# A change to a kernel

A Trainium2 kernel in raw Bass. Each change is traced through the code before it is run; then its result is given, and at the end why.

## The inputs

From the reference program:

~~~python
kernel_name = 'mk_hybrid_d1_jaxref_r8_95f911'
~~~

The reference program's inputs, by name, type and shape:

~~~text
L0_attn_a_x: float32 [2, 1024, 128]
L0_attn_a_W_kv_down: float32 [128, 128]
L0_attn_a_W_k_up: float32 [128, 128]
L0_attn_a_W_v_up: float32 [128, 128]
L0_attn_a_W_q: float32 [128, 128]
L0_attn_a_W_q_rope: float32 [128, 32]
L0_attn_a_W_k_rope: float32 [128, 32]
L0_attn_a_W_o: float32 [128, 128]
L0_attn_b_qkv_weights: float32 [128, 384]
L0_ffn_router_w: float32 [8, 128]
L0_ffn_w1: float32 [8, 128, 512]
L0_ffn_b1: float32 [8, 512]
L0_ffn_w2: float32 [8, 512, 128]
L0_ffn_b2: float32 [8, 128]
~~~

## The kernel

This version passes the check below. Parts that the changes do not touch are left out, as marked.

~~~python
from contextlib import ExitStack
import concourse.bass as bass
import numpy as np
from concourse import mybir
ALU = mybir.AluOpType
ACT = mybir.ActivationFunctionType
AX = mybir.AxisListType
F32 = mybir.dt.float32
BF16 = mybir.dt.bfloat16
I32 = mybir.dt.int32
P = 128
B, T, D = 2, 1024, 128
NT = B * T // P
NH, HD, DR = 16, 8, 32
CH = 512
NCH = B * T // CH
TPC = CH // P
NE, HID = 8, 512
HB = HID // P
CAPACITY = max(1, int(T * 2.0 / NE) + 1)
EPS = 1e-5
GH = 4
NG = NH // GH
GROUPS = B * NG
VW = 32
QSLOTS = {"a": (0, 0, 1, 1, 0, 2), "b": (0, 0, 1, 1, 0, 2, 1, 2, 2)}
KSLOTS = {"a": (0, 1, 0, 1, 2, 0), "b": (0, 1, 0, 1, 2, 0, 2, 1, 2)}
MSLOTS = {"a": 3, "b": 9}
NEG = -1.0e30
PAIRS = [(c, k) for c in range(T // CH) for k in range(0, TPC * (c + 1), 2)]
UNITS = len(PAIRS) * GH
PIECES = [[(0, 0, P, 0), (2, 0, 3 * P, P)], [(1, 0, 2 * P, 0), (5, CH, 2 * P, 2 * P)], [(3, 0, CH, 0)],
          [(4, 0, CH, 0)], [(4, CH, P, 0), (6, CH, 3 * P, P)], [(5, 0, CH, 0)], [(6, 0, CH, 0)],
          [(7, 0, CH, 0)], [(7, CH, CH, 0)]]
# ... lines 35 to 40 stand in the diff
def pair_tiles(pair):
    c, k0 = PAIRS[pair]
    out, col = [], 0
    for k in (k0, k0 + 1):
        first = max(0, k * P - c * CH)
        out.append((k, first, CH - first, col, k // TPC == c))
        col += CH - first
    return out, col
def chainer(engine, semaphore):
    count = [0]
    def link(instruction):
        count[0] += 1
        instruction.then_inc(semaphore, 1)
        engine.wait_ge(semaphore, count[0])
    return link
def first_signals(engine, semaphores):
    for semaphore in semaphores:
        engine.nop().then_inc(semaphore, 1)
def constants(nc, ctx, m, a):
    sem = lambda name: ctx.enter_context(nc.semaphore(name))
    zeroed, made, loaded, copied = sem("c_zeroed"), sem("c_made"), sem("c_loaded"), sem("c_copied")
    turned = sem("c_turned")
    with ExitStack() as local:
        sb = lambda name, shape, dt: local.enter_context(nc.sbuf_tensor(name, shape, dt))
        peers = sb("peers_f", [P, 2, P], F32)
        rw = sb("rw_rows", [NE, D], F32)
        b1 = sb("b1_rows", [NE * HB, P], F32)
        small = local.enter_context(nc.psum_tensor("c_turn", [P, CH], F32))
        with nc.Block() as block:
            @block.sync
            def _(sp):
                for c in range(NCH):
                    sp.dma_start(m.x[:, c * TPC:(c + 1) * TPC, :],
                                 a["x"].rearrange("b (t p) d -> p (b t) d", p=P)[:, c * TPC:(c + 1) * TPC, :]
                                 ).then_inc(loaded, 16)
                sp.dma_start(peers[:, :, :], a["peers"].rearrange("k p n -> p k n")).then_inc(loaded, 16)
                sp.dma_start(rw[:, :], a["router_w"]).then_inc(loaded, 16)
                sp.dma_start(b1[:, :], a["b1"].rearrange("e (j p) -> (e j) p", p=P)).then_inc(loaded, 16)
                sp.wait_ge(loaded, 16 * (NCH + 3))
            @block.gpsimd
            def _(pool):
                for t in (m.ident, m.ident_b, m.mask_st, m.mask_s):
                    pool.memset(t[:, :], 0.0).then_inc(zeroed, 1)
                pool.wait_ge(zeroed, 4)
                for t in (m.ident, m.ident_b):
                    pool.affine_select(out=t[:, :], in_=t[:, :], compare_op=ALU.not_equal, fill=1.0, base=0,
                                       pattern=[[-1, P]], channel_multiplier=1).then_inc(made, 1)
                pool.affine_select(out=m.mask_st[:, :], in_=m.mask_st[:, :], compare_op=ALU.is_ge, fill=NEG,
                                   base=0, pattern=[[1, P]], channel_multiplier=-1).then_inc(made, 1)
                pool.affine_select(out=m.mask_s[:, :], in_=m.mask_s[:, :], compare_op=ALU.is_ge, fill=NEG,
                                   base=0, pattern=[[-1, P]], channel_multiplier=1).then_inc(made, 1)
            @block.scalar
            def _(act):
                W = [(m.w_kv, a["W_kv_down"]), (m.w_k, a["W_k_up"]), (m.w_v, a["W_v_up"]), (m.w_q, a["W_q"]),
                     (m.w_o, a["W_o"]), (m.w_qkv, a["qkv"]), (m.tab, a["rope"].rearrange("k p t -> p k t")),
                     (m.tile_of, a["tile_of"])]
                for dst, src in W:
                    act.dma_start(dst[:], src).then_inc(m.weights_in, 16)
                for i, src in enumerate((a["W_q_rope"], a["W_k_rope"])):
                    act.dma_start(m.w_rope[:, i, 0, :], src).then_inc(m.weights_in, 16)
                    act.dma_start(m.w_rope[:, i, 1, :].rearrange("p (s r) -> p s r", s=2)[:, 0, :],
# ... lines 102 to 110 stand in the diff
                pe.wait_ge(made, 4)
                pe.transpose(small[:, 0:NE], rw[:, :], m.ident[0:NE, 0:NE]).then_inc(turned, 1)
                pe.transpose(small[:, P:P + NE * HB], b1[:, :], m.ident[0:NE * HB, 0:NE * HB]).then_inc(turned, 1)
            @block.vector
            def _(dve):
                dve.wait_ge(loaded, 16 * (NCH + 3))
                dve.tensor_copy(m.peers[:, :, :], peers[:, :, :]).then_inc(copied, 1)
                dve.wait_ge(turned, 2)
                dve.tensor_copy(m.rw_t[:, :], small[:, 0:NE]).then_inc(copied, 1)
                dve.tensor_copy(m.b1_t[:, :], small[:, P:P + NE * HB]).then_inc(copied, 1)
def norm_dve(nc, dve, m, s, st, mv, sc):
    for t in range(NT):
        dve.bn_stats(st[:, t, :], m.x[:, t, :]).then_inc(s.stats, 1)
    for t in range(NT):
        dve.wait_ge(s.stats, t + 1)
        dve.bn_aggr(mv[:, t, :], st[:, t, :]).then_inc(s.stats2, 1)
    dve.wait_ge(s.stats2, NT)
    link = chainer(dve, s.norm_chain)
    var, root, r, u = sc[:, 0, :], sc[:, 1, :], sc[:, 2, :], sc[:, 3, :]
    dve.tensor_scalar(var, mv[:, :, 1], EPS, None, ALU.add).then_inc(s.var_ready, 1)
    dve.wait_ge(s.root_ready, 1)
    link(dve.reciprocal(r, root))
    link(dve.tensor_tensor(u, r, r, ALU.mult))
    link(dve.tensor_tensor(u, u, var, ALU.mult))
    link(dve.tensor_scalar(u, u, -0.5, 1.5, ALU.mult, ALU.add))
    link(dve.tensor_tensor(r, r, u, ALU.mult))
    for t in range(NT):
        dve.tensor_scalar(m.xn[:, t, :], m.x[:, t, :], mv[:, t, 0:1], sc[:, 2, t:t + 1],
                          ALU.subtract, ALU.mult).then_inc(s.xn_ready, 1)
def norm_act_root(nc, act, s, sc):
    act.wait_ge(s.var_ready, 1)
    act.activation(sc[:, 1, :], sc[:, 0, :], ACT.Sqrt).then_inc(s.root_ready, 1)
class NormSemaphores:
    def __init__(self, sem):
        self.stats, self.stats2, self.norm_chain = sem("stats"), sem("stats2"), sem("norm_chain")
        self.var_ready, self.root_ready, self.xn_ready = sem("var_ready"), sem("root_ready"), sem("xn_ready")
class Memory:
    pass
def project(nc, ctx, m, a, kind):
    k = f"p{kind}"
    sem = lambda name: ctx.enter_context(nc.semaphore(f"{k}_{name}"))
    s = NormSemaphores(sem)
    turned, xt_ready, xt_free = sem("turned"), sem("xt_ready"), sem("xt_free")
    mm, ckv_ready, copied, split = sem("mm"), sem("ckv_ready"), sem("copied"), sem("split")
    chain, stored, first, ones_set = sem("chain"), sem("stored"), sem("first"), sem("ones_set")
    latent = kind == "a"
    with ExitStack() as local:
        sb = lambda name, shape, dt: local.enter_context(nc.sbuf_tensor(f"{k}_{name}", shape, dt))
        ps = lambda name, shape: local.enter_context(nc.psum_tensor(f"{k}_{name}", shape, F32))
        st, mv, sc = sb("st", [P, NT, 6], F32), sb("mv", [P, NT, 2], F32), sb("sc", [P, 4, NT], F32)
        xn_ps = ps("xn_ps", [P, 2, CH])
        one_ps, q_ps, k_ps, v_ps = ps("c_ps", [P, CH]), ps("q_ps", [P, CH]), ps("k_ps", [P, CH]), ps("v_ps", [P, CH])
        ckv = sb("ckv", [P, CH], F32)
        res = sb("res", [P, CH], F32)
        if latent:
            r_ps = ps("r_ps", [2 * DR, 2, CH])
            rot = sb("rot", [2 * DR, 2, CH], F32)
        parts = {"q": m.q_parts, "k": m.k_parts}
        n_mm = 5 if latent else 3
        def store(eng, name, b):
            for i in range(3):
                eng.dma_start(m.scratch[name][b * NG:(b + 1) * NG, i, :, :],
                              parts[name][:, i, b * T:(b + 1) * T]).then_inc(stored, 16)
        with nc.Block() as block:
            @block.vector
            def _(dve):
                norm_dve(nc, dve, m, s, st, mv, sc)
                link = chainer(dve, chain)
                def split_rest(src, dst, perm=None):
                    rows = src.shape[0]
                    shape = (lambda ap: ap.rearrange("p (s b) -> p b s", b=HD)) if perm else (lambda ap: ap)
                    left = res[0:rows, :].rearrange("p (b s) -> p b s", b=HD) if perm else res[0:rows, :]
                    link(dve.tensor_tensor(left, shape(src), dst[0], ALU.subtract))
                    link(dve.tensor_copy(dst[1], left))
                    link(dve.tensor_tensor(dst[2], left, dst[1], ALU.subtract))
                for c in range(NCH):
                    b, tok = c * CH // T, slice(c * CH, (c + 1) * CH)
                    dve.wait_ge(first, 2 * c + 1)
                    split_rest(q_ps[:, :], [m.q_parts[:, i, tok] for i in range(3)])
                    dve.wait_ge(first, 2 * c + 2)
# ... lines 191 to 201 left out
            def _(act):
                norm_act_root(nc, act, s, sc)
                for c in range(NCH):
                    tok = slice(c * CH, (c + 1) * CH)
                    act.wait_ge(turned, c + 1)
                    act.activation(m.xt[:, tok], xn_ps[:, c % 2, :], ACT.Copy).then_inc(xt_ready, 1)
                    base = n_mm * c
                    if latent:
                        act.wait_ge(mm, base + 1)
                        act.activation(ckv[:, :], one_ps[:, :], ACT.Copy).then_inc(ckv_ready, 1)
                        base += 1
                    act.wait_ge(mm, base + 1)
                    act.activation(m.q_parts[:, 0, tok], q_ps[:, :], ACT.Copy).then_inc(first, 1)
                    act.wait_ge(mm, base + 2)
                    if latent:
                        act.activation(k_dst(m, kind, c, 0), k_ps[:, :], ACT.Copy).then_inc(first, 1)
                    else:
                        act.activation(k_dst(m, kind, c, 0), k_ps[:, :].rearrange("p (s b) -> p b s", b=HD),
                                       ACT.Copy).then_inc(first, 1)
                    act.wait_ge(mm, n_mm * (c + 1))
                    act.activation(m.v[:, c * TPC:(c + 1) * TPC, :],
                                   v_ps[:, :].rearrange("p (t n) -> p t n", t=TPC), ACT.Copy).then_inc(copied, 1)
            @block.tensor
            def _(pe):
                for c in range(NCH):
# ... lines 227 to 251 left out
                    else:
                        pe.matmul(q_ps[:, :], m.w_qkv[:, 0:D], xt, start=True, stop=True).then_inc(mm, 1)
                        pe.matmul(k_ps[:, :], m.w_qkv[:, D:2 * D], xt, start=True, stop=True).then_inc(mm, 1)
                        for i in range(TPC):
                            last = pe.matmul(v_ps[:, i * P:(i + 1) * P], m.xt[:, c * CH + i * P:c * CH + (i + 1) * P],
                                             m.w_qkv[:, 2 * D:3 * D], start=True, stop=True)
# ... lines 258 to 282 left out
def attention(nc, ctx, m, kind):
    k = f"t{kind}"
    latent = kind == "a"
    sem = lambda name: ctx.enter_context(nc.semaphore(f"{k}_{name}"))
# ... lines 287 to 298 left out
    st_ready, exp_done, pv_done = sem("st_ready"), sem("exp_done"), sem("pv_done")
    mx_ready, mx_done = sem("mx_ready"), sem("mx_done")
    m_parts_ready, m_turned, m_copied, m_chain = sem("m_parts_ready"), sem("m_turned"), sem("m_copied"), sem("m_chain")
    o_copied, o_turned, o_done, o_chain = sem("o_copied"), sem("o_turned"), sem("o_done"), sem("o_chain")
    with ExitStack() as local:
        sb = lambda name, shape, dt: local.enter_context(nc.sbuf_tensor(f"{k}_{name}", shape, dt))
        ps = lambda name, shape, dt=F32: local.enter_context(nc.psum_tensor(f"{k}_{name}", shape, dt))
# ... lines 306 to 313 left out
        mrow = [sb(f"mrow_{i}", [P, GH, QT + QT // 2], F32) for i in range(2)]
        mleft = sb("mleft", [P, GH, QT], F32)
        mparts = sb("mparts", [P, 3, GH, QT], BF16)
        mt = sb("mt", [3 * GH * T // P, P], BF16)
        ot = sb("ot", [P, CH], F32)
# ... lines 319 to 321 left out
        o_ps = ps("o_ps", [P, CH])
# ... lines 323 to 327 left out
        pair = lambda n, p: 1 + n * len(PAIRS) + p
        piece = lambda n, v: 1 + n * GP + v
        chunk = lambda n, c: 1 + n * (T // CH) + c
# ... lines 331 to 336 left out
        with nc.Block() as block:
            @block.sync
            def _(sp):
# ... lines 340 to 354 left out
                def rope_rows(par, b, which):
                    for side, r0 in (("q", 0), ("k", DR)):
                        slots = QSLOT if side == "q" else KSLOT
                        if which == "m":
                            t = qm if side == "q" else km
                            for i in range(MSLOT):
                                src = m.r_parts[r0:r0 + DR, slots[i], bass.ds(b * T, T)]
                                sp.dma_start(t[par][DR * i:DR * (i + 1), :, :],
                                             src.rearrange("p (o t) -> p o t", o=1).to_broadcast([DR, GH, T])
                                             ).then_inc(opm_in[par], 16)
                        else:
                            t, tr = (q2, qr) if side == "q" else (k2, kr)
                            for i in range(NSLOT):
# ... lines 368 to 370 left out
                                else:
                                    sp.dma_start(t[par][DR * (i - 4):DR * (i - 3), :, :],
                                                 src.rearrange("p (o t) -> p o t", o=1).to_broadcast([DR, GH, T])
# ... lines 374 to 383 left out
                if latent:
                    rope_rows(0, 0, "2")
                sp.wait_ge(m_copied, 1)
                m_rows(0)
                def body(n, par, ahead1, ahead2):
                    if ahead1:
                        sp.wait_ge(st_ready, unit(n, 0))
                        load_2(n + 1, 1 - par)
                        if latent:
                            rope_rows(1 - par, batch_of(n + 1), "2")
                    if ahead2:
                        sp.wait_ge(mx_ready, piece(n + 1, 0))
                        load_m(n + 2, par)
                        if latent:
                            rope_rows(par, batch_of(n + 2), "m")
                    if ahead1:
                        sp.wait_ge(m_copied, n + 2)
                        m_rows(1 - par)
                def batch_of(n):
                    return n // NG if isinstance(n, int) else n // NG
                loop(sp, body)
            @block.gpsimd
            def _(pool):
                def copy_v(n, par, b, g):
                    pool.tensor_copy(vg[par][:, :, :, 0:HD],
                                     m.v[:, bass.ds(b * (T // P), T // P), bass.ds(g * GH * HD, GH * HD)]
                                     .rearrange("p t (h d) -> p t h d", h=GH)).then_inc(v_ready, 1)
                copy_v(0, 0, 0, 0)
                def body(n, par, ahead1, ahead2):
                    if ahead1:
                        pool.wait_ge(pv_done, pair(n, 0))
                        copy_v(n + 1, 1 - par, (n + 1) // NG, (n + 1) % NG)
                loop(pool, body)
            @block.tensor
            def _(pe):
                def max_piece(n, par, v):
                    h, pc = divmod(v, len(PIECES))
                    if v == 0:
                        pe.wait_ge(opm_in[par], (n // 2 + 1) * 16 * n_loadsm)
                    if not (isinstance(n, int) and n == 0 and v < 2):
                        pe.wait_ge(mx_done, piece(n, v - 1))
                    for q, k0, w, col in PIECES[pc]:
                        diagonal = k0 + w == (q + 1) * P
                        last = pe.matmul(mx[:, v % 2, col:col + w], qm[par][0:KM, h, q * P:(q + 1) * P],
                                         km[par][0:KM, h, k0:k0 + w], start=True, stop=not diagonal,
                                         skip_group_check=True)
                        if diagonal:
                            last = pe.matmul(mx[:, v % 2, col + w - P:col + w], m.ident_b[:, :], m.mask_s[:, :],
                                             start=False, stop=True, skip_group_check=True)
                    last.then_inc(mx_ready, 1)
                def score_unit(n, par, v):
                    p, h = divmod(v, GH)
                    if v == 0:
                        pe.wait_ge(op2_in[par], (n // 2 + 1) * 16 * n_loads2)
                        pe.wait_ge(m_in[par], (n // 2 + 1) * 16 * 3)
                    if not (isinstance(n, int) and n == 0 and v < 2):
                        pe.wait_ge(exp_done, unit(n, v - 1))
                    for key, q0, w, col, diagonal in pair_tiles(p)[0]:
                        q = slice(PAIRS[p][0] * CH + q0, PAIRS[p][0] * CH + q0 + w)
                        out = st[v % 2][:, col:col + w]
                        if latent:
                            pe.matmul(out, kr[par][:, key * P:(key + 1) * P], qr[par][:, q],
                                      start=True, stop=False, skip_group_check=True)
                        last = pe.matmul(out, k2[par][0:K2, h, key * P:(key + 1) * P], q2[par][0:K2, h, q],
                                         start=not latent, stop=not diagonal, skip_group_check=True)
                        if diagonal:
                            last = pe.matmul(st[v % 2][:, col:col + P], m.ident_b[:, :], m.mask_st[:, :],
                                             start=False, stop=True, skip_group_check=True)
                    last.then_inc(st_ready, 1)
                def values(n, par, p):
                    pe.wait_ge(exp_done, unit(n, (p + 1) * GH))
                    if p == 0:
                        pe.wait_ge(v_ready, n + 1)
                    if PAIRS[p][1] == 0:
                        pe.wait_ge(o_copied, chunk(n, PAIRS[p][0]))
                    for key, q0, w, col, diagonal in pair_tiles(p)[0]:
                        for h in range(GH):
                            last = pe.matmul(o_ps[VW * h:VW * (h + 1), q0:CH], vg[par][:, key, h, :],
                                             pt[p % 2][:, h, col:col + w], start=(key == 0),
                                             stop=(key == TPC * (PAIRS[p][0] + 1) - 1), skip_group_check=True)
# ... lines 464 to 469 stand in the diff
                def turn_m(n):
                    pe.wait_ge(m_parts_ready, n + 1)
                    pe.transpose(m_turn_ap(), mparts[:, :, :, :].rearrange("p a h q -> p (a h q)"),
                                 m.ident_b[:, :]).then_inc(m_turned, 1)
                first_signals(pe, (st_ready, pv_done, mx_ready, o_turned))
                for v in range(GP):
                    max_piece(0, 0, v)
                turn_m(0)
                for v in range(GP // 2):
                    max_piece(1, 1, v)
                for v in range(2):
                    score_unit(0, 0, v)
                def body(n, par, ahead1, ahead2):
                    for p in range(len(PAIRS)):
                        for h in range(GH):
                            v = p * GH + h
                            if v >= 2:
                                score_unit(n, par, v)
                            for x in unit_pieces(v):
                                if v < HALF and ahead1:
                                    max_piece(n + 1, 1 - par, x)
                                if v >= HALF and ahead2:
                                    max_piece(n + 2, par, x)
                            if p and h == 1:
                                values(n, par, p - 1)
# ... lines 495 to 502 stand in the diff
                    values(n, par, len(PAIRS) - 1)
                    if ahead1:
                        score_unit(n + 1, 1 - par, 1)
                        pe.wait_ge(m_copied, n + 2)
                    turn_out(n, 1)
# ... lines 508 to 513 stand in the diff
                            v = p * GH + h
                            cols = pair_tiles(p)[1]
                            act.wait_ge(st_ready, unit(n, v + 1))
                            if h == 0:
# ... lines 518 to 524 stand in the diff
                def take_max(n, par, v):
                    h, pc = divmod(v, len(PIECES))
                    dve.wait_ge(mx_ready, piece(n, v + 1))
                    for q, k0, w, col in PIECES[pc]:
                        at = q if k0 == 0 else q + QT // 2
# ... lines 530 to 561 stand in the diff
                    dve.reciprocal(rsum[:, :, :], turned[:, :, :, HD]).then_inc(o_chain, 1)
                    dve.wait_ge(o_chain, n * 2 + c + 1)
                    for h in range(GH):
                        dst = m.attn[:, bass.ds(b * (T // P) + c * TPC, TPC), bass.ds((g * GH + h) * HD, HD)]
# ... lines 566 to 575 stand in the diff
                def body(n, par, ahead1, ahead2):
                    b, g = n // NG, n % NG
                    for p in range(len(PAIRS)):
                        for h in range(GH):
                            v = p * GH + h
                            for x in unit_pieces(v):
                                if v < HALF and ahead1:
# ... lines 583 to 597 stand in the diff
    sem = lambda name: ctx.enter_context(nc.semaphore(f"o_{name}"))
    turned, copied, mm, added = sem("turned"), sem("copied"), sem("mm"), sem("added")
    with ExitStack() as local:
        t_ps = local.enter_context(nc.psum_tensor("o_t", [P, 2, CH], F32))
        y_ps = local.enter_context(nc.psum_tensor("o_y", [P, 2, CH], F32))
        with nc.Block() as block:
            @block.tensor
            def _(pe):
                for c in range(NCH):
                    if c >= 2:
                        pe.wait_ge(copied, c - 1)
                    for i in range(TPC):
                        last = pe.transpose(t_ps[:, c % 2, i * P:(i + 1) * P], m.attn[:, c * TPC + i, :], m.ident[:, :])
                    last.then_inc(turned, 1)
                    pe.wait_ge(copied, c + 1)
                    if c >= 2:
                        pe.wait_ge(added, c - 1)
                    for i in range(TPC):
                        last = pe.matmul(y_ps[:, c % 2, i * P:(i + 1) * P],
                                         m.xt[:, c * CH + i * P:c * CH + (i + 1) * P], m.w_o[:, :],
                                         start=True, stop=True)
                    last.then_inc(mm, 1)
            @block.scalar
            def _(act):
                for c in range(NCH):
                    act.wait_ge(turned, c + 1)
                    act.activation(m.xt[:, c * CH:(c + 1) * CH], t_ps[:, c % 2, :], ACT.Copy).then_inc(copied, 1)
            @block.vector
            def _(dve):
                for c in range(NCH):
                    dve.wait_ge(mm, c + 1)
                    xc = m.x[:, c * TPC:(c + 1) * TPC, :].rearrange("p t n -> p (t n)")
                    dve.tensor_tensor(xc, xc, y_ps[:, c % 2, :], ALU.add).then_inc(added, 1)
def add_heads(nc, ctx, m):
    added = ctx.enter_context(nc.semaphore("h_added"))
    with nc.Block() as block:
        @block.vector
        def _(dve):
            for c in range(NCH):
                xc, hc = (t[:, c * TPC:(c + 1) * TPC, :] for t in (m.x, m.attn))
                dve.tensor_tensor(xc, xc, hc, ALU.add).then_inc(added, 1)
def route(nc, ctx, m, a, k):
    sem = lambda name: ctx.enter_context(nc.semaphore(f"r{k}_{name}"))
    s = NormSemaphores(sem)
    turned, xt_ready, logits_ready = sem("turned"), sem("xt_ready"), sem("logits_ready")
    chain, shifted, exp_done, score_ready, t_turned = sem("chain"), sem("shifted"), sem("exp_done"), sem("score_ready"), sem("t_turned")
    count_ready, total_ready, gate_ready, g_turned, gate_copied = sem("count_ready"), sem("total_ready"), sem("gate_ready"), sem("g_turned"), sem("gate_copied")
    bias_rows, bias_mm, bias_added = sem("bias_rows"), sem("bias_mm"), sem("bias_added")
    BITS = range(29, -1, -1)
    with ExitStack() as local:
        sb = lambda name, shape, dt=F32: local.enter_context(nc.sbuf_tensor(f"r{k}_{name}", shape, dt))
        ps = lambda name, shape: local.enter_context(nc.psum_tensor(f"r{k}_{name}", shape, F32))
        st, mv, sc = sb("st", [P, NT, 6]), sb("mv", [P, NT, 2]), sb("sc", [P, 4, NT])
        xn_ps, l_ps, t_ps, c_ps = ps("xn_ps", [P, 2, CH]), ps("l_ps", [P, NT * NE]), ps("t_ps", [P, CH]), ps("c_ps", [P, 8])
        b_ps = ps("b_ps", [P, 2, CH])
        peak, e, total, score = sb("peak", [P, NT]), sb("e", [P, NT, NE]), sb("total", [P, NT]), sb("score", [P, NT, NE])
        rows = sb("rows", [P, P])
        trial = sb("trial", [P, 1], I32)
        drop = sb("drop", [P, 1], I32)
        above, count, totals = sb("above", [P, P]), sb("count", [P, 2], BF16), sb("totals", [P, 2])
        tied, order, need, take = sb("tied", [P, P]), sb("order", [P, P]), sb("need", [P, 1]), sb("take", [P, P])
        gate_rows = sb("gate_rows", [P, P])
        b2_sel = sb("b2_sel", [P, 4, D])
        n_count = len(BITS) + 1
        with nc.Block() as block:
            @block.vector
            def _(dve):
                norm_dve(nc, dve, m, s, st, mv, sc)
                link = chainer(dve, chain)
                for r in range(4):
                    link(dve.tensor_scalar(b2_sel[:, r, :], m.b2_rep[:, :], m.tile_of[:, r:r + 1], None, ALU.mult))
                dve.memset(trial[:, :], 1 << BITS[0]).then_inc(bias_rows, 1)
                dve.wait_ge(logits_ready, 1)
                l = l_ps[:, :].rearrange("p (t e) -> p t e", e=NE)
                each = lambda ap: ap.rearrange("p (t o) -> p t o", o=1).to_broadcast([P, NT, NE])
                link(dve.tensor_reduce(peak[:, :], l, AX.X, ALU.max))
                dve.tensor_tensor(e[:, :, :], l, each(peak[:, :]), ALU.subtract).then_inc(shifted, 1)
                dve.wait_ge(exp_done, 1)
                link(dve.tensor_reduce(total[:, :], e[:, :, :], AX.X, ALU.add))
                link(dve.reciprocal(total[:, :], total[:, :]))
# ... lines 678 to 711 left out
            def _(act):
                norm_act_root(nc, act, s, sc)
                for c in range(NCH):
                    act.wait_ge(turned, c + 1)
                    act.activation(m.xt[:, c * CH:(c + 1) * CH], xn_ps[:, c % 2, :], ACT.Copy).then_inc(xt_ready, 1)
                act.wait_ge(shifted, 1)
                act.activation(e[:, :, :], e[:, :, :], ACT.Exp).then_inc(exp_done, 1)
            @block.tensor
            def _(pe):
# ... lines 721 to 727 left out
                for t in range(NT):
                    pe.wait_ge(xt_ready, t // TPC + 1)
                    last = pe.matmul(l_ps[:, t * NE:(t + 1) * NE], m.xt[:, t * P:(t + 1) * P], m.rw_t[:, :],
# ... lines 731 to 750 left out
def experts(nc, ctx, m, a, k):
    sem = lambda name: ctx.enter_context(nc.semaphore(f"e{k}_{name}"))
# ... lines 753 to 755 left out
    with ExitStack() as local:
        sb = lambda name, shape: local.enter_context(nc.sbuf_tensor(f"e{k}_{name}", shape, F32))
        ps = lambda name, shape: local.enter_context(nc.psum_tensor(f"e{k}_{name}", shape, F32))
        w1 = [sb(f"w1_{i}", [P, HID]) for i in range(2)]
        w2 = [sb(f"w2_{i}", [P, HB, D]) for i in range(2)]
# ... lines 761 to 766 left out
        def loop(engine, body, signals):
            first_signals(engine, signals)
            with engine.Fori(0, NE // 2) as i:
                for par in range(2):
                    body(i * 2 + par, par)
        with nc.Block() as block:
            @block.sync
            def _(sp):
# ... lines 775 to 779 left out
                with sp.Fori(0, NE // 2 - 1) as i:
# ... lines 781 to 806 left out
            def _(act):
                def body(e, par):
                    act.activation(b1[par][:, :], m.b1_t[:, bass.ds(e * HB, HB)], ACT.Copy).then_inc(b1_set, 1)
# ... lines 810 to 818 left out
            def _(dve):
                def body(e, par):
                    for c in range(NCH):
                        dve.wait_ge(y_mm, chunks(e, c + 1))
                        dve.wait_ge(added, chunks(e, 0))
                        for i in range(TPC):
                            t = c * TPC + i
                            last = dve.scalar_tensor_tensor(out=m.x[:, t, :], in0=y_ps[:, c % 2, i * P:(i + 1) * P],
                                                            scalar=m.gate[:, bass.ds(e + t * NE, 1)], in1=m.x[:, t, :],
# ... lines 828 to 830 left out
def block_kernel(nc, a, out):
    with ExitStack() as ctx:
        sb = lambda name, shape, dt=F32: ctx.enter_context(nc.sbuf_tensor(name, shape, dt))
        m = Memory()
        m.x = sb("x", [P, NT, D])
        m.xn = sb("xn", [P, NT, D])
        m.xt = sb("xt", [P, B * T])
        m.attn = sb("attn", [P, NT, D])
        m.v = sb("v", [P, NT, D])
# ... lines 840 to 844 left out
        m.w_kv = sb("w_kv", [P, D])
        m.w_k = sb("w_k", [P, D])
        m.w_v = sb("w_v", [P, D])
        m.w_q = sb("w_q", [P, D])
        m.w_o = sb("w_o", [P, D])
        m.w_qkv = sb("w_qkv", [P, 3 * D])
# ... lines 851 to 853 left out
        m.b2_rep = sb("b2_rep", [P, D])
        m.peers = sb("peers", [P, 2, P], BF16)
        m.rw_t = sb("rw_t", [P, NE])
        m.b1_t = sb("b1_t", [P, NE * HB])
        m.gate = sb("gate", [P, NT * NE])
        m.k2 = [sb(f"k2_{i}", [P, GH, T], BF16) for i in range(2)]
        m.vg = [sb(f"vg_{i}", [P, T // P, GH, VW]) for i in range(2)]
        m.weights_in = ctx.enter_context(nc.semaphore("weights_in"))
# ... lines 862 to 889 left out
def tables():
# ... lines 891 to 896 left out
    batch, tile, expert = p // (P // B), p // NE, p % NE
# ... lines 898 to 901 left out
_INS = {"x": "L0_attn_a_x", "W_kv_down": "L0_attn_a_W_kv_down", "W_k_up": "L0_attn_a_W_k_up",
        "W_v_up": "L0_attn_a_W_v_up", "W_q": "L0_attn_a_W_q", "W_q_rope": "L0_attn_a_W_q_rope",
        "W_k_rope": "L0_attn_a_W_k_rope", "W_o": "L0_attn_a_W_o", "qkv": "L0_attn_b_qkv_weights",
        "router_w": "L0_ffn_router_w", "w1": "L0_ffn_w1", "b1": "L0_ffn_b1", "w2": "L0_ffn_w2", "b2": "L0_ffn_b2"}
def kernel(**inputs):
# ... lines 907 to 915 left out
    out = nc.dram_tensor("out_0", (B, T, D), F32, kind="ExternalOutput").ap()
# ... lines 917 to 919 left out
~~~

## The check

Each version is built for the chip and then run in the instruction-level simulator with its race detector on. The run must end, and the outputs must be finite and agree with the reference within bounds. A version can fail by a data race, a semaphore race, a deadlock, NaN or inf, wrong values, a read of memory that it has not written, or a refusal by the build. The simulator fills memory that was never written with NaN and refuses most reads of bytes that still belong to an earlier tile.

## Change 1, to the kernel above

~~~diff
--- before.py
+++ after.py
@@ -35,6 +35,7 @@
 QT = T // P
 HALF = UNITS // 2
 GP = GH * len(PIECES)
+SPLIT_STEPS = 6
 UP = GP / UNITS
 def unit_pieces(v):
     return [(x + GP // 2) % GP for x in range(int(v * UP), int((v + 1) * UP))]
@@ -102,9 +103,9 @@
                                   src[:, DR // 2:DR]).then_inc(m.weights_in, 16)
                     act.dma_start(m.w_rope[:, i, 1, :].rearrange("p (s r) -> p s r", s=2)[:, 1, :],
                                   src[:, 0:DR // 2]).then_inc(m.weights_in, 16)
-                for t in range(NT):
-                    act.dma_start(m.b2_rep[t * NE:(t + 1) * NE, :], a["b2"]).then_inc(m.weights_in, 16)
-                act.wait_ge(m.weights_in, 16 * (len(W) + 6 + NT))
+                act.dma_start(m.b2_rep[:, :], a["b2"].rearrange("(o e) d -> o e d", o=1).to_broadcast([NT, NE, D])
+                              ).then_inc(m.weights_in, 16)
+                act.wait_ge(m.weights_in, 16 * (len(W) + 6 + 1))
             @block.tensor
             def _(pe):
                 pe.wait_ge(loaded, 16 * (NCH + 3))
@@ -464,6 +465,7 @@
                     last.then_inc(pv_done, 1)
                 def turn_out(n, c):
                     pe.wait_ge(o_copied, chunk(n, c + 1))
+                    pe.wait_ge(o_done, chunk(n, c))
                     for i in range(TPC):
                         last = pe.transpose(t_ps[:, i * P:(i + 1) * P], ot[:, i * P:(i + 1) * P], m.ident[:, :])
                     last.then_inc(o_turned, 1)
@@ -495,8 +497,8 @@
                             if p == 3 and h == 3:
                                 pe.wait_ge(m_copied, n + 1)
                                 turn_out(n, 0)
-                            if p == 4 and h == 2 and ahead1:
-                                pe.wait_ge(o_done, n * 2 + 1)
+                            if p == 4 and h == 3 and ahead1:
+                                pe.wait_ge(o_done, chunk(n, 1))
                                 turn_m(n + 1)
                     if ahead1:
                         score_unit(n + 1, 1 - par, 0)
@@ -508,6 +510,10 @@
                 loop(pe, body)
             @block.scalar
             def _(act):
+                def copy_o(n, p):
+                    act.wait_ge(pv_done, pair(n, p + 1))
+                    act.wait_ge(o_turned, chunk(n, PAIRS[p][0]))
+                    act.activation(ot[:, :], o_ps[:, :], ACT.Copy).then_inc(o_copied, 1)
                 def body(n, par, ahead1, ahead2):
                     for p in range(len(PAIRS)):
                         for h in range(GH):
@@ -518,7 +524,10 @@
                                 act.wait_ge(pv_done, pair(n, max(p - 1, 0)))
                             act.activation(pt[p % 2][:, h, 0:cols], st[v % 2][:, 0:cols], ACT.Exp,
                                            scale=scale).then_inc(exp_done, 1)
-                first_signals(act, (exp_done,))
+                            if p == 2 and h == 2:
+                                copy_o(n, 1)
+                    copy_o(n, len(PAIRS) - 1)
+                first_signals(act, (exp_done, o_copied))
                 loop(act, body)
             @block.vector
             def _(dve):
@@ -530,32 +539,30 @@
                         last = dve.tensor_reduce(mrow[par][:, h, at:at + 1], mx[:, v % 2, col:col + w], AX.X,
                                                  ALU.max, negate=True)
                     last.then_inc(mx_done, 1)
-                def split_m(n, par):
+                def split_m(n, par, step):
                     top, second = mrow[par][:, :, 0:QT], mrow[par][:, :, QT:]
-                    steps = 5
-                    dve.wait_ge(mx_done, piece(n + 1, 0))
-                    dve.tensor_tensor(mrow[par][:, :, QT // 2:QT], mrow[par][:, :, QT // 2:QT], second,
-                                      ALU.min).then_inc(m_chain, 1)
-                    dve.wait_ge(m_chain, n * steps + 1)
-                    dve.tensor_copy(mparts[:, 0, :, :], top).then_inc(m_chain, 1)
-                    dve.wait_ge(m_chain, n * steps + 2)
-                    dve.tensor_tensor(mleft[:, :, :], top, mparts[:, 0, :, :], ALU.subtract).then_inc(m_chain, 1)
-                    dve.wait_ge(m_chain, n * steps + 3)
-                    dve.tensor_copy(mparts[:, 1, :, :], mleft[:, :, :]).then_inc(m_chain, 1)
-                    dve.wait_ge(m_chain, n * steps + 4)
-                    dve.tensor_tensor(mleft[:, :, :], mleft[:, :, :], mparts[:, 1, :, :],
-                                      ALU.subtract).then_inc(m_chain, 1)
-                    dve.wait_ge(m_chain, n * steps + 5)
-                    dve.tensor_copy(mparts[:, 2, :, :], mleft[:, :, :]).then_inc(m_parts_ready, 1)
+                    if step == 0:
+                        dve.wait_ge(mx_done, piece(n + 1, 0))
+                        dve.tensor_tensor(mrow[par][:, :, QT // 2:QT], mrow[par][:, :, QT // 2:QT], second,
+                                          ALU.min).then_inc(m_chain, 1)
+                        return
+                    dve.wait_ge(m_chain, n * (SPLIT_STEPS - 1) + step)
+                    if step == 1:
+                        dve.tensor_copy(mparts[:, 0, :, :], top).then_inc(m_chain, 1)
+                    if step == 2:
+                        dve.tensor_tensor(mleft[:, :, :], top, mparts[:, 0, :, :], ALU.subtract).then_inc(m_chain, 1)
+                    if step == 3:
+                        dve.tensor_copy(mparts[:, 1, :, :], mleft[:, :, :]).then_inc(m_chain, 1)
+                    if step == 4:
+                        dve.tensor_tensor(mleft[:, :, :], mleft[:, :, :], mparts[:, 1, :, :],
+                                          ALU.subtract).then_inc(m_chain, 1)
+                    if step == 5:
+                        dve.tensor_copy(mparts[:, 2, :, :], mleft[:, :, :]).then_inc(m_parts_ready, 1)
                 def copy_m(n, par):
                     dve.wait_ge(m_turned, n + 1)
                     if not (isinstance(n, int) and n == 0):
                         dve.wait_ge(m_in[1 - par], ((n - 1) // 2 + 1) * 16 * 3)
                     dve.tensor_copy(mt[:, :], m_turn_ap()).then_inc(m_copied, 1)
-                def copy_o(n, p):
-                    dve.wait_ge(pv_done, pair(n, p + 1))
-                    dve.wait_ge(o_turned, chunk(n, PAIRS[p][0]))
-                    dve.tensor_copy(ot[:, :], o_ps[:, :]).then_inc(o_copied, 1)
                 def normalise(n, c, b, g):
                     dve.wait_ge(o_turned, chunk(n, c + 1))
                     turned = t_ps[:, :].rearrange("p (i h w) -> p i h w", i=TPC, h=GH)
@@ -566,10 +573,11 @@
                         last = dve.tensor_tensor(dst, turned[:, :, h, 0:HD],
                                                  rsum[:, :, h:h + 1].to_broadcast([P, TPC, HD]), ALU.mult)
                     last.then_inc(o_done, 1)
-                first_signals(dve, (mx_done, o_copied))
+                first_signals(dve, (mx_done, o_done))
                 for v in range(GP):
                     take_max(0, 0, v)
-                split_m(0, 0)
+                for step in range(SPLIT_STEPS):
+                    split_m(0, 0, step)
                 copy_m(0, 0)
                 for v in range(GP // 2):
                     take_max(1, 1, v)
@@ -583,15 +591,12 @@
                                     take_max(n + 1, 1 - par, x)
                                 if v >= HALF and ahead2:
                                     take_max(n + 2, par, x)
-                            if v == HALF - 1 and ahead1:
-                                split_m(n + 1, 1 - par)
-                            if p == 2 and h == 1:
-                                copy_o(n, 1)
-                            if p == 3 and h == 3:
+                            if HALF <= v < HALF + SPLIT_STEPS and ahead1:
+                                split_m(n + 1, 1 - par, v - HALF)
+                            if p == 4 and h == 0:
                                 normalise(n, 0, b, g)
-                            if p == 4 and h == 2 and ahead1:
+                            if p == 5 and h == 0 and ahead1:
                                 copy_m(n + 1, 1 - par)
-                    copy_o(n, len(PAIRS) - 1)
                     normalise(n, 1, b, g)
                 loop(dve, body)
 def output_projection(nc, ctx, m):
~~~

### Trace

**1. The diff, hunk by hunk.**
- Adds constant `SPLIT_STEPS = 6`.
- `m.b2_rep`: 16 DMAs become one with a broadcast source. The `weights_in` wait changes from `len(W)+6+NT` to `len(W)+6+1`.
- `turn_out`: adds a PE wait on `o_done` before writing `t_ps`.
- `turn_m(n+1)` moves from p=4,h=2 to p=4,h=3, with its wait now `chunk(n, 1)`.
- `copy_o` moves from the DVE to ACT (reads `o_ps`, writes `ot`, signals `o_copied`). The first signal of `o_copied` moves to ACT.
- `split_m` is cut into six steps at v = 12..17 (`mrow`, `mparts`, `mleft`, `m_chain`, `m_parts_ready`).
- DVE first signals are now `(mx_done, o_done)`.
- `normalise(n,0)` moves to p=4,h=0 and `copy_m(n+1)` to p=5,h=0.

**2. Numbers.** `PAIRS` = (0,0),(0,2),(1,0),(1,2),(1,4),(1,6), so there are 6 pairs, `UNITS`=24, `HALF`=12, `GP`=36, `UP`=1.5. `pair(n,p)`=1+6n+p, `chunk(n,c)`=1+2n+c, `piece(n,v)`=1+36n+v. The line defining `unit` is left out. Its uses fit 1+24n+v.

**3. The b2 DMA.** The source is `a["b2"]` [8,128], seen as [1,8,128] and broadcast to [16,8,128]. Element (t,e,d) is number (8t+e)·128+d, and the destination [128,128] puts that at partition 8t+e. The old code wrote `b2_rep[t * NE:(t + 1) * NE, :]` from b2, so the bytes are the same. Is a 3-D source against a 2-D destination refused? `store` in the passing code pairs a 3-D slice `m.scratch[name][b*NG:(b+1)*NG, i, :, :]` with the 2-D `parts[name][:, i, ...]`, so the builder takes unequal ranks of equal size. The SBUF side steps partitions in dim 0 only. The Trainium skill's DMA page lets a source repeat; only a destination may not name an element twice. Every destination element is named once.

**4. The wait count.** `W` has 8 entries. The two rope weights take 3 DMAs each, making 6. One more for b2 gives 15·16 = 240, and the wait is 16·(8+6+1) = 240. It is the full sum, so all data has landed. Whether an omitted line also waits on `weights_in` cannot be seen. The printed lines show this wait only.

**5. `o_done` counts.** The first signal gives 1, and each `normalise` adds 1. After `normalise(n,0)` it is 2n+2, after `normalise(n,1)` 2n+3.
- `turn_out(0,0)` waits 1, met by the first signal.
- `turn_out(n,1)` waits 2n+2: `normalise(n,0)` has read `t_ps`.
- `turn_out(n+1,0)` waits 2n+3: `normalise(n,1)` has read it.
- `turn_m(n+1)` waits 2n+2, again `normalise(n,0)`. The old wait `n * 2 + 1` had no first signal and meant the same.

The old order of `turn_out(n,1)` behind `normalise(n,0)` came through DVE order and `o_copied`. With the copy on ACT that link is gone, and the new wait replaces it.

**6. `t_ps` and the `m_turn_ap()` region.** That helper is left out; suppose it shares the `t_ps` bank. `turn_m(n+1)` comes after `normalise(n,0)` by `o_done`. Then `copy_m(n+1)` reads it after `m_turned`. `turn_out(n,1)` follows `pe.wait_ge(m_copied, n + 2)`. For n=0 the first `turn_out(0,0)` follows `m_copied >= 1`. In the last trip there is no `turn_m`. No PE write meets a DVE read of the bank.

**7. `o_ps` between PE and ACT.** `copy_o(n,1)` waits `pv_done` at `pair(n,2)` = 6n+3, so values for p=0,1 have finished. The next writer, `values(n,2)`, has `PAIRS[2][1] == 0` and waits `o_copied >= chunk(n,1)` = 2n+2, which is the first signal, 2n earlier copies and this one. `copy_o(n,5)` waits `pair(n,6)`. `values(n+1,0)` waits `chunk(n+1,0)` = 2n+3, which needs that copy. Could a PE write and the ACT read share the bank at once? Both sides are closed by these waits. ACT may read PSUM and write fp32 SBUF, and Copy into `ot` in F32 keeps the values.

**8. `ot`.** The ACT write of `copy_o(n,1)` waits `o_turned >= 2n+1`, so `turn_out(n-1,1)` has read `ot`. `copy_o(n,5)` waits 2n+2, which is `turn_out(n,0)`. Reads wait `o_copied` at `chunk(n,c+1)`: 2n+2 and 2n+3. These match the ACT increments one for one, and only ACT now increments `o_copied`.

**9. Does ACT's new wait lock with PE?** ACT at v=10 does the exp, then waits for `values(n,1)`. PE issues that at p=2,h=1 (v=9), before `score_unit(10)`, and it needs exps 0..7 only. So it is met. Its `o_turned` wait concerns the previous body. `values(n,2)` at v=13 needs `copy_o(n,1)`, which ACT does before exp 11. At the end ACT waits for `values(n,5)`, behind `score_unit(n+1,0)`, which needs exp 22 and the `m_in` rows. `score_unit(n+1,1)` needs exp 23, issued before the final copy. No cycle is found here.

**10. Does the DVE lock with PE?** At v=16 the DVE waits for `turn_out(n,0)`, at v=15 on PE. Of the DVE, PE's pieces up to v=15 need only earlier `take_max` calls, which the DVE issues before v=16. `turn_out(n,0)` needs ACT's copy from v=10. `turn_m` at v=19 needs `m_parts_ready` from DVE v=17 and `o_done` from v=16. The DVE's v=17 needs PE pieces of v=17, issued before 19. `copy_m` at v=20 needs `m_turned` from PE v=19. SP then moves the rows on `m_copied >= n+2`, and `score_unit(n+1,0)` after PE v=23 waits for them. The DVE does not wait on anything past PE's position until `normalise(n,1)`, which waits for `turn_out(n,1)`. That needs `normalise(n,0)` and ACT's final copy, both before it. The chain ends.

**11. `split_m` steps.** For group n+1, steps 0..4 each add 1 to `m_chain`, five per group. Step s waits `(n+1)*5 + s`: step 1 waits for the first of this group, step 5 for the fifth. For group 0 the thresholds are 1..5; for group 7 they are 36..40. Each read after write (`mrow`, `mparts`, `mleft`) is behind a wait on its producer, as it was.

**12. Is `mrow` mixed by the interleaving?** For v<12 the pieces are 18..35 of n+1; from v=12 they are 0..17 of n+2, written to `mrow[par]`. The split touches `mrow[1 - par]`. Step 0 waits `piece(n+2,0)` = 1+36(n+2), all of n+1's takes. At v=12 one take of n+2 has been issued ahead of the wait, which adds an increment after the ones needed. Does that let the wait pass early? All `mx_done` increments after the start are DVE instructions, and the Trainium skill's PSUM page calls the VectorE queue strict FIFO, so the threshold still means the 36(n+2) earlier ones. The next writer of `mrow[1 - par]` is `take_max(n+3)` at v≥12 of the next body, long after steps 1 and 2 were waited for.

**13. `mparts`, `mleft` and `rsum`.** Step 1 of group n+1 overwrites `mparts`, last read by `turn_m(n)`; the DVE waited `m_turned` in `copy_m(n)`. Step 5's previous read of `mleft` is behind the same chain through `m_parts_ready`. `rsum` is rewritten in `normalise(n,1)` only after `o_turned`, whose `turn_out` waited for `o_done` of `normalise(n,0)`. The one for `(n+1,0)` is ordered likewise by 2n+3.

**14. Tail groups.** With n=6, `ahead1` holds, so the split, `turn_m(7)` and `copy_m(7)` all occur. With n=7 none of the three does. `normalise(7,0)` and both copies are unconditional on both sides.

**15. Weighing.** No fault is found. The riskiest new access is ACT's read of `o_ps` together with the loosened `t_ps` order. The first is closed by `o_copied` at `chunk(n, PAIRS[p][0])`, the second by `pe.wait_ge(o_done, chunk(n, c))`. What remains open is small: unseen users of `weights_in` and the builder's treatment of the broadcast source. The forecast is a pass.

Verdict before the run: it passes the check (chance of passing: 91 in 100).

### Result

The version passed the check.

## Why change 1 passed

A near version failed with a data race:

~~~text
PsumBankConflict: PSUM bank conflict (core 0): PE WRITE(ta_t_ps) and the earlier DVE READ(ta_t_ps) both use PSUM bank 7, partitions 0-31, and nothing orders them: the earlier instruction is DVE instruction #620 and engine PE is only synchronized with DVE instructions through #615.
Prior Instruction I-3818 : DVE TensorTensor out=[dt.float32@attn_set+1624:[[2048, 128], [128, 4], [1, 8]]] in=[dt.float32@ta_t_ps_set+96:[[512, 128], [128, 4], [1, 8]], dt.float32@ta_rsum_set+3:[[16, 128], [4, 4], [0, 8]]] op=AluOpType.mult  update:S[ta_o_done]++1
[cut]
~~~

From that version to this one:

~~~diff
--- before.py
+++ after.py
@@ -466,4 +466,5 @@
                 def turn_out(n, c):
                     pe.wait_ge(o_copied, chunk(n, c + 1))
+                    pe.wait_ge(o_done, chunk(n, c))
                     for i in range(TPC):
                         last = pe.transpose(t_ps[:, i * P:(i + 1) * P], ot[:, i * P:(i + 1) * P], m.ident[:, :])
@@ -498,5 +499,5 @@
                                 turn_out(n, 0)
                             if p == 4 and h == 3 and ahead1:
-                                pe.wait_ge(o_done, n * 2 + 1)
+                                pe.wait_ge(o_done, chunk(n, 1))
                                 turn_m(n + 1)
                     if ahead1:
@@ -573,5 +574,5 @@
                                                  rsum[:, :, h:h + 1].to_broadcast([P, TPC, HD]), ALU.mult)
                     last.then_inc(o_done, 1)
-                first_signals(dve, (mx_done,))
+                first_signals(dve, (mx_done, o_done))
                 for v in range(GP):
                     take_max(0, 0, v)
~~~

The easiest place to break was `t_ps`. Moving `copy_o` from DVE to ACT removes an implied order. Before, the copies that raised `o_copied` ran on DVE behind the previous `normalise`, so `turn_out` followed its reads. ACT's increments carry no such order.

`pe.wait_ge(o_done, chunk(n, c))` restores it, together with the first signal in `(mx_done, o_done)`.

The near version lacks both. Its message names DVE #620, a multiply writing `attn_set+1624`. 1624 = 12·128 + 88 is tile 12 and head 11, so this is head 3 of `normalise(6,1)`. The PE write is likely `turn_out(7,0)`. The last body runs no `max_piece`, so PE has no `mx_done` wait to order it. "Through #615" fits `copy_m(7)`, then the reciprocal and four multiplies.

Here `turn_out(7,0)` waits for 15: one first signal plus fourteen `normalise` calls. The rule is in the message and the PSUM page of the Trainium skill: two engines on one bank and quadrant need an order.

The trace in hindsight. The forecast was right. Step 5 decided it: 2n+2 and 2n+3 increments of `o_done` match the waits, and it says the new wait replaces the order lost with the DVE copy. Step 2 took `unit` from its uses. Step 6 supposed that `m_turn_ap()` shares the `t_ps` bank; no printed line shows it. Step 4 could not see other users of `weights_in`. For the simulator, the pass settles the doubts about the b2 broadcast source and about other waits on `weights_in`, and it found no deadlock. Not run on a chip.

To carry over. When a PSUM copy moves to another engine, list the reads that its old queue place kept ahead of its semaphore, and check each has its own wait, above all in the last trip, where look-ahead waits vanish.
